# A change to a kernel

A Trainium2 kernel in raw Bass. Each change is traced through the code before it is run; then its result is given, and at the end why.

## The inputs

From the reference program:

~~~python
kernel_name = 'mk_decoder_postln_d2_seqx_r2_49fa31'
~~~

The reference program's inputs, by name, type and shape:

~~~text
x: float32 [2, 2048, 512]
ctx_1024: float32 [2, 77, 512]
L0_attn_A: float32 [512, 16, 16]
L0_attn_Bp: float32 [512, 16]
L0_attn_Cp: float32 [512, 16]
L0_attn_Dp: float32 [512]
L0_attn_Wg: float32 [512, 512]
L0_attn_bg: float32 [512]
L0_attn_gamma: float32 [512]
L0_attn_beta: float32 [512]
L0_xattn_Wk: float32 [512, 512]
L0_xattn_Wv: float32 [512, 512]
L0_xattn_bv: float32 [512]
L0_xattn_Wq: float32 [512, 512]
L0_xattn_bq: float32 [512]
L0_xattn_Wo: float32 [512, 512]
L0_xattn_bo: float32 [512]
L0_ffn_w_gate: float32 [1536, 512]
L0_ffn_w_up: float32 [1536, 512]
L0_ffn_w_down: float32 [512, 1536]
L1_attn_in_proj_w: float32 [2048, 512]
L1_attn_conv_w: float32 [1024, 1, 4]
L1_attn_conv_b: float32 [1024]
L1_attn_x_proj_w: float32 [33, 1024]
L1_attn_dt_proj_w: float32 [1024, 1]
L1_attn_dt_proj_b: float32 [1024]
L1_attn_A_log: float32 [16]
L1_attn_D: float32 [1024]
L1_attn_out_proj_w: float32 [512, 1024]
L1_attn_ln_g: float32 [1024]
L1_attn_ln_b: float32 [1024]
L1_xattn_Wq: float32 [512, 512]
L1_xattn_bq: float32 [512]
L1_xattn_Wk: float32 [512, 512]
L1_xattn_bk: float32 [512]
L1_xattn_Wv: float32 [512, 512]
L1_xattn_bv: float32 [512]
L1_xattn_Wo: float32 [512, 512]
L1_xattn_bo: float32 [512]
L1_ffn_rhs: float32 [512, 512]
~~~

## The kernel

This version passes the check below. Parts that the changes do not touch are left out, as marked.

~~~python
from contextlib import ExitStack
import numpy as np
import concourse.bass as bass
from concourse import mybir
ALU = mybir.AluOpType
ACT = mybir.ActivationFunctionType
AX = mybir.AxisListType
F32 = mybir.dt.float32
BF16 = mybir.dt.bfloat16
B, L, D = 2, 2048, 512
T = B * L
P = 128
# ... lines 13 to 54 left out
    NS = 4
# ... lines 56 to 437 left out
def ssm_stage(nc, xgp, keep, hp_d, mask, ygp):
# ... lines 439 to 441 left out
    with ExitStack() as ctx:
# ... lines 443 to 482 left out
        def _(pool):
# ... lines 484 to 498 left out
            def outputs(i):
                for u in range(2):
                    pool.wait_ge(ymm[u], 1 + i)
                    expand(nc.gpsimd, ob[:, u], keep["ck"][:, groups(i, u)], msk[:]).then_inc(obx[u], 1)
            inputs(0)
            for i in range(NP):
                for l in range(LV):
                    level(i, l)
                    if l == 3:
                        outputs(i)
# ... lines 509 to 1229 left out
NS = 16
# ... lines 1231 to 1504 left out
            def dts(m, cs):
                for c in cs:
                    i = m * CB + c
                    dve.wait_ge(ln, 1 + i + 1)
                    dve.wait_ge(pt1, 1 + i + 1)
                    nc.vector.tensor_tensor(lb[:, i % LB], lb[:, i % LB], V[:, m % 2, c], ALU.add).then_inc(ds, 1)
                for c in cs:
                    i = m * CB + c
                    dve.wait_ge(ds, 1 + i + 1)
                    nc.vector.tensor_scalar(Wm[:, m % 2, c], lb[:, i % LB], 1e-4, 10.0, ALU.max, ALU.min).then_inc(dtk, 1)
            def gather_bounds():
                dve.wait_ge(xr_, 1 + 2 * NB)
                dve.wait_ge(umd, 1 + 2 * NB)
                dve.wait_ge(bq, 2)
                nc.vector.tensor_reduce(q3[0:1, 0:1], xmx[0:1], AX.X, ALU.max).then_inc(bq, 1)
                nc.vector.tensor_scalar(xmn[:], xmn[:], -1.0, None, ALU.mult).then_inc(bv, 1)
                dve.wait_ge(bv, 2)
                nc.vector.tensor_reduce(q3[0:1, 1:2], xmn[0:1], AX.X, ALU.max).then_inc(bq, 1)
                nc.vector.tensor_tensor(xmx[:], xmx[:], xmn[:], ALU.max).then_inc(bv, 1)
                nc.vector.tensor_reduce(um[:], mxu[:].rearrange("p n c -> p c n"), AX.X, ALU.max).then_inc(bv, 1)
                dve.wait_ge(bv, 4)
                nc.vector.tensor_scalar(xmx[:], xmx[:], isb[:, 0:1], None, ALU.mult).then_inc(ak, 1)
                dve.wait_ge(ak, 3)
                nc.vector.tensor_reduce(q3[0:NX, 2:3], xmx[:], AX.X, ALU.max).then_inc(bq, 1)
            def bounds():
                dve.wait_ge(br, 4)
                nc.vector.tensor_scalar(vb[:, 0], wd[:], r3[:, 0:1], None, ALU.mult).then_inc(ak, 1)
                nc.vector.tensor_scalar(vb[:, 1], wd[:], r3[:, 1:2], -1.0, ALU.mult, ALU.mult).then_inc(ak, 1)
                dve.wait_ge(ak, 5)
                nc.vector.tensor_tensor(vb[:, 0], vb[:, 0], vb[:, 1], ALU.max).then_inc(ak, 1)
                dve.wait_ge(ak, 6)
                nc.vector.tensor_tensor(vb[:, 0], vb[:, 0], bd[:], ALU.add).then_inc(bv, 1)
                nc.vector.tensor_scalar(slow[:], slow[:], -1.0, 1e-30, ALU.mult, ALU.max).then_inc(nok, 1)
                dve.wait_ge(nok, 6)
                nc.vector.reciprocal(slow[:], slow[:]).then_inc(nok, 1)
                dve.wait_ge(nok, 7)
                dve.wait_ge(bl, 3)
                nc.vector.tensor_scalar(eb[:], vb[:, 1], 1.00001, 1e-4, ALU.mult, ALU.max).then_inc(ak, 1)
                dve.wait_ge(ak, 7)
                nc.vector.tensor_scalar(eb[:], eb[:], 10.0, None, ALU.min).then_inc(ak, 1)
                dve.wait_ge(ak, 8)
                nc.vector.scalar_tensor_tensor(out=hb_[:, 0], in0=eb[:], scalar=slow[:, 0:1], in1=um[:], op0=ALU.add, op1=ALU.mult).then_inc(ak, 1)
                nc.vector.tensor_tensor(hb_[:, 1], eb[:], um[:], ALU.mult).then_inc(ak, 1)
                dve.wait_ge(ak, 10)
                nc.vector.tensor_reduce(viol[:, 0:2], hb_[:], AX.X, ALU.max).then_inc(ak, 1)
                dve.wait_ge(ak, 11)
                nc.vector.tensor_scalar(viol[:, 0:1], viol[:, 0:1], r3[:, 2:3], 99.9, ALU.mult, ALU.is_gt).then_inc(ak, 1)
                nc.vector.tensor_scalar(viol[:, 1:2], viol[:, 1:2], r3[:, 2:3], 9.99, ALU.mult, ALU.is_gt).then_inc(ak, 1)
                nc.vector.tensor_scalar(viol[:, 2:3], fast[:], -1.999, None, ALU.is_lt).then_inc(ak, 1)
                dve.wait_ge(ak, 14)
            for n in range(NB):
                m, l = n - 1, n - 2
                if n == NB // B:
                    dve.wait_ge(cv, 1 + n * CB)
                    nc.vector.memset(xi[:, n % 2, :, 0:3], 0.0).then_inc(hz, 1)
                    dve.wait_ge(hz, 2)
                for c in range(CB):
                    conv(n, c)
                    if l >= 0 and c in (0, 1, 2):
                        dts(l, ((0, 1), (4, 5), (6, 7))[c])
                        if c == 0:
                            dts(l, (2, 3))
                    if m >= 0 and c in (3, 4):
                        largest_u(m, c - 3)
                    if m >= 0 and c == 5:
                        extremes(m)
            for c in range(0, CB, 2):
                dts(NB - 2, (c, c + 1))
            largest_u(NB - 1, 0)
            largest_u(NB - 1, 1)
            extremes(NB - 1)
            gather_bounds()
            for c in range(CB):
                dts(NB - 1, (c,))
            bounds()
I32 = mybir.dt.int32
EXP_LOW = 2.0611536224385579e-09
TC = 1024
def scan_stage(nc, keepA, viol, ident, win_t, dt_d, w_d, xd_d, xt_d, y_d, z_d):
    NCH = T // TC
# ... lines 1585 to 1590 stand in the diff
        idn = s.sb("idn", [P, P])
        Bm, Cm = s.sb("Bm", [P, NS, TC]), s.sb("Cm", [P, NS, TC])
        dt, w = s.sb("dt", [P, 2, TC]), s.sb("w", [P, 2, TC])
        X = s.sb("X", [P, RX, TC])
        Z = s.sb("Z", [P, RZ, TC])
        H = s.sb("H", [P, TC])
        xz, wz, zo = s.sb("xz", [P, KD, TB]), s.sb("wz", [P, KD, P]), s.sb("zo", [P, TB])
        yo = s.sb("yo", [P, TC])
        hc = s.sb("hc", [P, CU])
        tmp = s.sb("tmp", [P, 1])
        fl, fa, fi = s.sb("fl", [P, 1]), s.sb("fa", [P, 1]), s.sb("fi", [P, 1], I32)
        A = s.ps("A", [P, 2, TC])
        yp = s.ps("yp", [P, TC])
        zp = s.ps("zp", [P, 2, TB])
        cst, f1, f2, f3, ex, db, sn, cd, yev, yst, zm, zev, zst, seen = [
            s.sem(n) for n in ("cst", "f1", "f2", "f3", "ex", "db", "sn", "cd", "yev", "yst", "zm", "zev", "zst", "seen")]
        cp, mm, hcs = s.sem("cp", free=2), s.sem("mm", free=RZ), s.sem("hcs", free=8)
        bc = [s.sem(f"bc{n}") for n in range(NS)]
        din = [s.sem(f"din{n}") for n in range(2)]
        xin, wzi = [[s.sem(f"{n}{q}") for q in range(KD)] for n in ("xin", "wzi")]
        s.start()
        block = ctx.enter_context(nc.Block())
        def place(k):
# ... lines 1614 to 1622 stand in the diff
        UZ = 8
        NT = NU_ // UZ
        @block.sync
        def _(sp):
            sp.dma_start(idn[:], ident).then_inc(cst, 16)
            def load_dt_w(j):
                i, c = divmod(j, CB)
                cols = slice(i * TC, (i + 1) * TC)
                sp.dma_start(dt[:, j % 2], dt_d[c * P:(c + 1) * P, cols]).then_inc(din[j % 2], 16)
                sp.dma_start(w[:, j % 2], w_d[c * P:(c + 1) * P, cols]).then_inc(din[j % 2], 16)
            def load_b_c(i, n):
                cols = slice(i * TC, (i + 1) * TC)
                sp.dma_start(Bm[:, n], xd_d[1 + n:2 + n, cols].partition_broadcast(P)).then_inc(bc[n], 16)
                sp.dma_start(Cm[:, n], xd_d[1 + NS + n:2 + NS + n, cols].partition_broadcast(P)).then_inc(bc[n], 16)
            def load_xz(t, q):
                sp.dma_start(xz[:, q], xt_d[q * P:(q + 1) * P, t // CB * TB:(t // CB + 1) * TB]).then_inc(xin[q], 16)
            def load_wz(t, q):
                c = t % CB
                sp.dma_start(wz[:, q], win_t[q * P:(q + 1) * P, DI + c * P:DI + (c + 1) * P]).then_inc(wzi[q], 16)
            load_dt_w(0)
            for n in range(NS):
                load_b_c(0, n)
                if n % 4 == 3:
                    load_xz(0, n // 4)
                    load_wz(0, n // 4)
            load_dt_w(1)
            for k in range(NU_):
                i, c, n = place(k)
                j, t, q = k // NS, k // UZ, k // 2 % KD
                if n == 0 and j and j + 1 < NCH * CB:
                    sp.wait_ge(ex, 1 + j * NS)
                    sp.wait_ge(db, 1 + j * NS)
                    load_dt_w(j + 1)
                if c == CB - 1 and i + 1 < NCH:
                    if on_pool(n):
                        sp.wait_ge(cp, 3 + pooled(k) + 1)
                    else:
                        sp.wait_ge(cd, 1 + k - pooled(k) + 1)
                    load_b_c(i + 1, n)
                if k % 2 and t + 1 < NT:
                    sp.wait_ge(zm, 1 + t * KD + q + 1)
                    load_wz(t + 1, q)
                    if (t + 1) % CB == 0:
                        load_xz(t + 1, q)
                if k % UZ == 4 and t:
                    sp.wait_ge(zev, 1 + t)
                    sp.dma_start(z_d[(t - 1) % CB * P:((t - 1) % CB + 1) * P, (t - 1) // CB * TB:((t - 1) // CB + 1) * TB], zo[:]).then_inc(zst, 16)
            sp.wait_ge(zev, 1 + NT)
            sp.dma_start(z_d[(CB - 1) * P:CB * P, (T // TB - 1) * TB:T], zo[:]).then_inc(zst, 16)
            sp.wait_ge(zst, 1 + NT * 16)
        @block.gpsimd
        def _(pool):
            pool.wait_ge(f1, 2)
            nc.gpsimd.partition_all_reduce(fa[:], fl[:], P, bass.bass_isa.ReduceOp.max).then_inc(f2, 1)
            def products(k):
                i, c, n = place(k)
                j = k // NS
                pool.wait_ge(bc[n], 1 + (i + 1) * 32)
                pool.wait_ge(din[j % 2], 1 + (j // 2 + 1) * 32)
                if k >= RX:
                    pool.wait_ge(sn, 1 + k - RX + 1)
                nc.gpsimd.tensor_tensor(X[:, k % RX], Bm[:, n], w[:, j % 2], ALU.mult).then_inc(db, 1)
            def outputs(k):
                _, _, n = place(k)
                pool.wait_ge(sn, 1 + k + 1)
                pool.wait_ge(mm, 1 + k + 1)
                nc.gpsimd.tensor_tensor(Z[:, k % RZ], H[:], Cm[:, n], ALU.mult).then_inc(cp, 1)
            for k in range(NU_):
# ... lines 1691 to 1697 stand in the diff
                _, _, n = place(k)
                j = k // NS
                act.wait_ge(din[j % 2], 1 + (j // 2 + 1) * 32)
                if k > 1 and not on_pool((k - 2) % NS):
                    act.wait_ge(hcs, 9 + carried(k - 2))
                nc.scalar.activation(A[:, k % 2], dt[:, j % 2], ACT.Exp, scale=keepA[:, n:n + 1]).then_inc(ex, 1)
            def carry(k):
                i, _, n = place(k)
                if on_pool(n):
                    act.wait_ge(sn, 1 + k + 1)
                    last = H[:, TC - 1:TC]
                else:
                    act.wait_ge(cd, 1 + k - pooled(k) + 1)
                    last = A[:, k % 2, TC - 1:TC]
                if i % CPB == 0:
                    nc.scalar.copy(hc[:, k % CU:k % CU + 1], last).then_inc(hcs, 1)
            def store(j):
                i, c = divmod(j, CB)
                act.wait_ge(mm, 1 + RZ + (j + 1) * NS)
                act.wait_ge(yst, 1 + j * 16)
                nc.scalar.copy(yo[:], yp[:]).then_inc(yev, 1)
                act.wait_ge(yev, 1 + j + 1)
                act.dma_start(y_d[c * P:(c + 1) * P, i * TC:(i + 1) * TC], yo[:]).then_inc(yst, 16)
            def keep_z(t):
                act.wait_ge(zm, 1 + (t + 1) * KD)
                act.wait_ge(zst, 1 + t * 16)
                nc.scalar.copy(zo[:], zp[:, t % 2]).then_inc(zev, 1)
            decay(0)
            decay(1)
            for k in range(NU_):
                carry(k)
                if k + 2 < NU_:
                    decay(k + 2)
                if k >= NS and k % NS == 1:
                    store(k // NS - 1)
                if k >= UZ and k % UZ == 3:
                    keep_z(k // UZ - 1)
            store(NU_ // NS - 1)
            keep_z(NT - 1)
            act.wait_ge(yst, 1 + NU_ // NS * 16)
        @block.tensor
        def _(pe):
            pe.wait_ge(cst, 17)
            for k in range(NU_):
                _, _, n = place(k)
                j = k // NS
                if on_pool(n):
                    pe.wait_ge(cp, 3 + pooled(k) + 1)
                else:
                    pe.wait_ge(cd, 1 + k - pooled(k) + 1)
                if n == 0:
                    pe.wait_ge(yev, 1 + j)
                for e in range(TC // TB):
                    last = nc.tensor.matmul(yp[:, e * TB:(e + 1) * TB], idn[:], Z[:, k % RZ, e * TB:(e + 1) * TB], start=(n == 0), stop=(n == NS - 1))
                last.then_inc(mm, 1)
                if k % 2:
                    t, q = k // UZ, k // 2 % KD
                    pe.wait_ge(xin[q], 1 + (t // CB + 1) * 16)
                    pe.wait_ge(wzi[q], 1 + (t + 1) * 16)
                    if q == 0:
                        pe.wait_ge(zev, 1 + max(t - 1, 0))
                    nc.tensor.matmul(zp[:, t % 2], wz[:, q], xz[:, q], start=(q == 0), stop=(q == KD - 1)).then_inc(zm, 1)
        @block.vector
        def _(dve):
            nc.vector.tensor_reduce(fl[:], viol[:], AX.X, ALU.max).then_inc(f1, 1)
            dve.wait_ge(f2, 2)
            nc.vector.tensor_copy(fi[:], fa[:]).then_inc(f3, 1)
            dve.wait_ge(f3, 2)
            nc.vector.sem_inc(seen)
            flag = dve.value_load(fi[0:1, 0:1], min_val=0, max_val=1)
            with dve.If(flag == 0):
                for k in range(NU_):
                    i, _, n = place(k)
                    a, h = A[:, k % 2], H[:]
                    first = i % CPB == 0
                    dve.wait_ge(ex, 1 + k + 1)
# ... lines 1774 to 1780 stand in the diff
                    if not on_pool(n):
                        dve.wait_ge(sn, 1 + k + 1)
                        dve.wait_ge(mm, 1 + k + 1)
                        dve.wait_ge(bc[n], 1 + (i + 1) * 32)
                        nc.vector.tensor_tensor(Z[:, k % RZ], a, Cm[:, n], ALU.mult).then_inc(cd, 1)
            with dve.If(flag == 1):
                with dve.Fori(0, B) as b:
                    for r in range(CPB):
                        with dve.Fori(0, CB) as c:
                            for n in range(NS):
                                j = (b * CPB + r) * CB + c
                                k = j * NS + n
                                a, x = A[:, n % 2], X[:, n % RX]
                                h = H[:] if on_pool(n) else a
# ... lines 1795 to 1801 stand in the diff
                                    dve.wait_ge(hcs, 9 + b * CU + CU)
                                nc.vector.sem_inc(seen)
                                nc.vector.tensor_scalar(a, a, EXP_LOW, None, ALU.max)
                                nc.vector.tensor_scalar(x, x, 10.0, -10.0, ALU.min, ALU.max)
                                dve.drain()
                                if r == 0:
                                    nc.vector.tensor_scalar(h[:, 0:1], x[:, 0:1], 100.0, -100.0, ALU.min, ALU.max)
                                else:
                                    nc.vector.scalar_tensor_tensor(out=tmp[:], in0=a[:, 0:1], scalar=hc[:, bass.ds(c * NS + n, 1)], in1=x[:, 0:1], op0=ALU.mult, op1=ALU.add)
                                    dve.drain()
                                    nc.vector.tensor_scalar(h[:, 0:1], tmp[:], 100.0, -100.0, ALU.min, ALU.max)
                                with dve.Fori(1, TC) as t:
                                    dve.drain()
                                    nc.vector.scalar_tensor_tensor(out=tmp[:], in0=a[:, bass.ds(t, 1)], scalar=h[:, bass.ds(t - 1, 1)], in1=x[:, bass.ds(t, 1)], op0=ALU.mult, op1=ALU.add)
                                    dve.drain()
                                    nc.vector.tensor_scalar(h[:, bass.ds(t, 1)], tmp[:], 100.0, -100.0, ALU.min, ALU.max)
                                dve.drain().then_inc(sn, 1)
                                if not on_pool(n):
                                    dve.wait_ge(sn, 1 + k + 1)
                                    dve.wait_ge(mm, 1 + k + 1)
                                    dve.wait_ge(bc[n], 1 + (b * CPB + r) * 32 + 32)
                                    nc.vector.sem_inc(seen)
                                    nc.vector.tensor_tensor(Z[:, n % RZ], a, Cm[:, n], ALU.mult).then_inc(cd, 1)
def outer_stage(nc, ln_g, ln_b, skip, wout_t, y_d, u_d, z_d, x3_d, x4_d):
    with ExitStack() as ctx:
        s = Scope(nc, ctx, "ou")
        mean = s.sb("mean", [P, P])
        gc, bc, dc = s.sb("gc", [P, CB]), s.sb("bc", [P, CB]), s.sb("dc", [P, CB])
        wo = s.sb("wo", [P, CB, D])
        eps = s.sb("eps", [P, 1])
        y, z = s.sb("y", [P, 2, CB, TB]), s.sb("z", [P, 2, CB, TB])
        sq, u = s.sb("sq", [P, CB, TB]), s.sb("u", [P, CB, TB])
        rt = s.sb("rt", [P, 2, TB])
        x, o = s.sb("x", [P, NU, D]), s.sb("o", [P, NU, D])
        pm = s.ps("pm", [P, 2, TB])
        po = s.ps("po", [P, NU, D])
        nn = Norms(s, "nn")
        names = ("cst", "yin0", "yin1", "uin", "zin", "xin", "mm", "ctr", "sqd", "vm", "sd", "rs", "nr", "gb", "du", "gz", "om", "res", "ook",
                 "st", "seen", "zs")
        q = {n: s.sem(n) for n in names}
        s.start()
        block = ctx.enter_context(nc.Block())
        NB = T // TB
        yv, uv, zv = [d.rearrange("(c p) t -> p c t", p=P) for d in (y_d, u_d, z_d)]
        xr = x3_d.rearrange("(n a p) d -> n p a d", a=NU, p=P)
        xo = x4_d.rearrange("(n a p) d -> n p a d", a=NU, p=P)
        def blocks(eng, front, pair, back):
            front(0, 0)
            with eng.Fori(0, NB // 2 - 1) as j:
                pair(j * 2 + 1, j * 2, 1, True)
                pair(j * 2 + 2, j * 2 + 1, 0, True)
            pair(NB - 1, NB - 2, 1, False)
            back(NB - 1, 1)
        @block.sync
        def _(sp):
            for t, v in ((gc, ln_g), (bc, ln_b), (dc, skip), (wo, wout_t.rearrange("(k p) e -> p k e", p=P))):
                sp.dma_start(t[:], v).then_inc(q["cst"], 16)
            def load_y(n, v, gated):
                sp.wait_ge(q["gz"], 1 + gated * CB)
                sp.sem_inc(q["seen"])
                sp.dma_start(y[:, v], yv[:, :, bass.ds(n * TB, TB)]).then_inc(q[f"yin{v}"], 16)
            def load_u(n):
                sp.wait_ge(q["du"], 1 + n * CB)
                sp.sem_inc(q["seen"])
                sp.dma_start(u[:], uv[:, :, bass.ds(n * TB, TB)]).then_inc(q["uin"], 16)
            def load_z(n, v, projected):
                sp.wait_ge(q["om"], 1 + projected * NU)
                sp.wait_ge(q["zin"], 1 + n * 16)
                sp.sem_inc(q["seen"])
                sp.dma_start(z[:, v], zv[:, :, bass.ds(n * TB, TB)]).then_inc(q["zin"], 16)
            def load_x(m):
                sp.wait_ge(q["ook"], 1 + m * NU)
                sp.sem_inc(q["seen"])
                sp.dma_start(x[:], xr[bass.ds(m, 1)].rearrange("n p a d -> (n p) a d")).then_inc(q["xin"], 16)
            def store(m):
                sp.wait_ge(q["ook"], 1 + m * NU + NU)
                sp.sem_inc(q["seen"])
                sp.dma_start(xo[bass.ds(m, 1)].rearrange("n p a d -> (n p) a d"), o[:]).then_inc(q["st"], 16)
            def front(n, v):
                load_y(0, 0, 0)
# ... lines 1882 to 2432 left out
~~~

## The check

Each version is built for the chip and then run in the instruction-level simulator with its race detector on. The run must end, and the outputs must be finite and agree with the reference within bounds. A version can fail by a data race, a semaphore race, a deadlock, NaN or inf, wrong values, a read of memory that it has not written, or a refusal by the build. The simulator fills memory that was never written with NaN and refuses most reads of bytes that still belong to an earlier tile.

## Change 1, to the kernel above

~~~diff
--- before.py
+++ after.py
@@ -1585,6 +1585,7 @@
     CPB = NCH // B
     NU_ = NCH * CB * NS
     CU = CB * NS
+    PN = NS // 3
     RX, RZ = 4, 4
     with ExitStack() as ctx:
         s = Scope(nc, ctx, "sc")
@@ -1614,9 +1615,11 @@
             i, c, n = k // CU, k // NS % CB, k % NS
             return i, c, n
         def on_pool(n):
-            return n % 4 == 3
+            return n % 3 == 2 and n < NS - 1
         def pooled(k):
-            return k // 4
+            return k // NS * PN + k % NS // 3
+        def pooled_last(k):
+            return k - 3 if k % NS > 2 else k - 4
         def carried(k):
             i, _, _ = place(k)
             return i // CPB * CU + (k % CU + 1 if i % CPB == 0 else CU)
@@ -1691,7 +1694,7 @@
                 products(k)
                 if k >= 2 and on_pool((k - 2) % NS):
                     outputs(k - 2)
-            outputs(NU_ - 1)
+            outputs(NU_ - 2)
         @block.scalar
         def _(act):
             def decay(k):
@@ -1774,7 +1777,7 @@
                     dve.wait_ge(db, 1 + k + 1)
                     if on_pool(n):
                         dve.wait_ge(cp, 3 + pooled(k))
-                        dve.wait_ge(hcs, 9 + (carried(k - 4) if k >= 4 else 0))
+                        dve.wait_ge(hcs, 9 + (carried(pooled_last(k)) if k >= 4 else 0))
                     if not first:
                         dve.wait_ge(hcs, 9 + i // CPB * CU + k % CU + 1)
                     nc.vector.tensor_tensor_scan(h if on_pool(n) else a, a, X[:, k % RX], 0.0 if first else hc[:, k % CU:k % CU + 1], ALU.mult, ALU.add).then_inc(sn, 1)
@@ -1795,7 +1798,7 @@
                                 dve.wait_ge(ex, 1 + k + 1)
                                 dve.wait_ge(db, 1 + k + 1)
                                 if on_pool(n):
-                                    dve.wait_ge(cp, 3 + j * 4 + n // 4)
+                                    dve.wait_ge(cp, 3 + j * PN + n // 3)
                                 if r == 0:
                                     dve.wait_ge(hcs, 2 + b * CU + c * NS + n)
                                 else:
~~~

### Trace

1. The hunks, in diff order.
 - `PN = NS // 3` is a new constant: 16 // 3 = 5.
 - `on_pool`, `pooled` and the new `pooled_last` alter which units go through `H` and the Pool engine, and every wait on `cp` and `cd` that counts them.
 - `outputs(NU_ - 1)` becomes `outputs(NU_ - 2)`, touching the tail of the Pool stream (`H`, `Z`, `cp`).
 - The DVE fast path waits `hcs` on `carried(pooled_last(k))` in place of `carried(k - 4)`.
 - The DVE loop path waits `cp` at `3 + j * PN + n // 3`.
 - No tile shape, slot count, bank or operand kind changes.

2. `on_pool(n)`: `n % 3 == 2 and n < NS - 1` gives n = 2, 5, 8, 11, 14, five units, matching PN. n = 15 has 15 % 3 = 0, so the second clause drops nothing.

3. `pooled(k)` must equal the number of pooled units before k. Within a group `n // 3` gives n=0..2: 0; n=3..5: 1; n=6..8: 2; n=12..14: 4; n=15: 5. The true counts are the same (unit 2 counts from n=3 on, unit 14 only at n=15). At k=16 the value is 5 + 0 = 5, so the wrap is exact. For non-pooled units `1 + k - pooled(k) + 1` is 1 plus the number of `cd` increments through k: k=3 gives 3 - 1 + 1 = 3 (units 0, 1, 3); k=15 gives 11, and 16 - 5 = 11. These agree.

4. `pooled_last(k)`, called only for pooled k: k=5 gives 2, k=14 gives 11. k=18 has n=2, not above 2, so it gives 14, which is pooled. k=2 is guarded by `k >= 4`. The name is defined in the same function, before the blocks that call it.

5. Does each pooled unit reach `outputs` exactly once? The loop calls `outputs(k - 2)` for `on_pool((k - 2) % NS)`, so k=4 runs unit 2 and k=16 runs unit 14. The last trip, k = NU_-1, looks at NU_-3, which is n=13 and not pooled. Unit NU_-2 is n=14 and remains; `outputs(NU_ - 2)` issues it. NU_-1 is n=15, now a DVE unit, whose `Z` comes from `if not on_pool(n)`. Total is five `cp` per 16 units, none missing or doubled.

6. Reuse of `H`, now three units apart instead of four. Scan k=5 writes `H`. Readers of unit 2 are the Pool product and the ACT copy. `dve.wait_ge(cp, 3 + pooled(k))` is 4; with two free counts and the base of 1, that is met only after output 2. `hcs` needs 9 + carried(2) = 9 + 3 = 12, so copies 0, 1, 2 have finished (base 9). For k=18: cp 3 + 5 = 8 and hcs 9 + carried(14) = 24, fifteen copies. In a chunk with `i % CPB` nonzero, `carried` gives the full CU and no copy reads `H`. Both readers are closed.

7. The loop path has only a loose `hcs` wait for r == 0: `2 + b * CU + c * NS + n`, which with base 9 promises copies only through eight units back. Can unit K overwrite `H` before the copy of unit K-3 finishes? DVE also waits `ex, 1 + k + 1`. `decay(k)` is preceded on ACT by `act.wait_ge(hcs, 9 + carried(k - 2))` whenever k-2 is not pooled. For pooled n = 2, 5, 8, 11, 14 the unit two back has n = 0, 3, 6, 9, 12, none pooled. So `ex` for k implies the copy of k-2, hence of k-3 (or k-4 at n=2). Closed by that ACT wait. Its `cp` value j*5 + n//3 equals `pooled(k)`: j=1, n=2 gives 5.

8. Reuse of `A[:, k % 2]`. After a pooled k, `decay(k + 2)` skips the `hcs` wait, but `carry(k)` earlier on ACT has waited `sn, 1 + k + 1`, so the scan's read of `A` has finished, and a pooled copy reads `H`, not `A`. After a non-pooled k, `carry(k)` waits on `cd` and `decay` waits on the copy. k=15 is newly in this second class: cd 1 + 15 - 5 + 1 = 12, base 1 plus eleven. Adjacent units use different bank pairs (1024 fp32 is two banks), so no new bank sharing arises.

9. `Z` and `X` rings of four. Writer of `Z` at k waits `mm, 1 + k + 1`; with base 5 that is matmuls through k-4, on either engine. PE waits on `cp` or `cd` for exactly unit k, as counted in step 3. `products(k)` waits for scan k-4. The engine choice does not enter those.

10. `Bm`, `Cm` reload at `c == CB - 1`: n=14 waits `cp, 3 + pooled(k) + 1`, after its Pool product; n=15 waits on `cd`, after the DVE product. Reading `Bm` finished before that scan, through `db`. Pool waits `bc[n]` in `products`, DVE in the product itself, so each reader of `Cm` has its load.

11. Is there a cycle? `outputs(14)` now stands after `products(16)`. At a chunk edge that product needs `bc[0]` of the next chunk and the next `dt`/`w`. SP issues load 0 at n=0 of the same group, before it waits on unit 14, and `load_dt_w(j + 1)` at n == 0 too. `products(16)` also needs scan 12 only. Scan 18 needs output 14, which needs scan 14 and matmul 10. No loop.

12. `store(0)` on ACT at k=17 needs all 16 matmuls: output 14 needs `products(16)`, and unit 15 is DVE's own. PE holds matmul 16 for `yev`. ACT reaches that store after `carry(17)`, which needs `Z` 17, whose slot needs matmul 13. DVE's `Z` 19 needs matmul 15. The chain advances. At the end PE takes unit NU_-2 from step 5 and NU_-1 from DVE.

13. Operand legality: Pool still touches only `X`, `Bm`, `w`, `H`, `Z`, `Cm`, all SBUF, as the Trainium skill demands since GPSIMD cannot reach PSUM. The arithmetic of each unit is unchanged. The factor 5 in a loop-variable expression for `wait_ge` is new; the Trainium skill does not say anything against it, and the line already multiplies j to form k.

14. Weighing: no fault is found. The riskiest new access is the scan's overwrite of `H` three units after the previous one, closed in the fast path by `cp` and `carried(pooled_last(k))` and in the loop path by `cp` and by `ex` behind the ACT `hcs` wait. A pass is expected.

Verdict before the run: it passes the check (chance of passing: 92 in 100).

### Result

The version passed the check. It also gave the right result on a Trainium2 chip.

## Why change 1 passed

A near version deadlocked:

~~~text
DeadlockException: Deadlock detected!
simulate(): machine quiescent with 24 timeline(s) still parked — deadlock:
  Core 0: PL waits for DVE, DVE waits for PL.
  The program has branches, so an instruction said to be still to come may never run.
  Core 0: PL is stuck at I-18627 (EventSemaphore, just before kernel.py:1692): sc_sn (Sem106) is 3 and must be >= 4. DVE I-26071 (TensorScalarPtr, kernel.py:1783) would add 1, but comes 1 instruction after I-26070, where DVE is stuck; 541 more instructions would add to it.
[cut]
~~~

From that version to this one:

~~~diff
--- before.py
+++ after.py
@@ -1618,5 +1618,5 @@
             return n % 3 == 2 and n < NS - 1
         def pooled(k):
-            return k // NS * PN + (k % NS + 1) // 3
+            return k // NS * PN + k % NS // 3
         def pooled_last(k):
             return k - 3 if k % NS > 2 else k - 4
~~~

The likeliest place to break was the count of Pool units before k, which `dve.wait_ge(cp, 3 + pooled(k))` turns into the guard on overwriting `H`. `cp` is declared with `free=2`, and its waits write 3 plus a count where the waits on a semaphore without `free` write 1 plus a count, so it starts at 3. With `k % NS // 3` the first Pool unit, k=2, has pooled 0 and waits for 3, already met. k=5 waits for 4, after output 2; k=18 waits for 8, after five outputs.

The near version wrote `(k % NS + 1) // 3`. It agrees at every non-pooled n (n=3: 1, n=15: 5) but gives one more at n = 2, 5, 8, 11, 14. At k=2 the DVE then waits for `cp` 4, which only unit 2's own product supplies. That product waits `pool.wait_ge(sn, 1 + k + 1)`, that is 4. The message shows this: `sc_sn` is 3 (scans 0 and 1 done), PL needs 4, and the increment is the instruction after the DVE's stop, likely the scan of unit 2. The message does not name the `cp` wait; the code does.

The deciding rule, from the code: a `cp` wait that stands before the scan of unit k may count only units before k; the waits of SP and PE, `3 + pooled(k) + 1`, rightly count unit k too. The near version on a chip: not run.

The trace in hindsight. Step 3 decided it: "n=0..2: 0; n=3..5: 1" is the very count that the near version got wrong, and its recount holds (11 `cd` and 5 `cp` per group of 16). Step 6 then uses it for `H`, though its first trip is k=5, not k=2.

One false step: 13, "Pool still touches only `X`, `Bm`, `w`, `H`, `Z`, `Cm`". The block also runs `partition_all_reduce(fa[:], fl[:], ...)`; both are `s.sb` tiles, so the SBUF conclusion stands. The same step says that "the line already multiplies j to form k"; the old `cp` line multiplied j by 4, and k is formed on a line of its own, `k = j * NS + n`.

The result settles that the build takes the factor 5 in the loop-path wait, a doubt step 13 left to a missing rule. Whether the run took the loop path is not printed.

To carry over. When a change alters which units go to another engine, evaluate the closed-form count at the first moved unit itself: a guard on that unit must not count its own increment, and agreement at the other units does not show this.
